# A change to a kernel

A Trainium2 kernel in raw Bass. Each change is traced through the code before it is run; then its result is given, and at the end why.

## The inputs

From the reference program:

~~~python
kernel_name = 'mk_pixart_seq_d2_seqx_r2_0ed7fa'
~~~

The reference program's inputs, by name, type and shape:

~~~text
x: float32 [8, 224, 512]
cond_1024: float32 [8, 512]
ctx_1024: float32 [8, 750, 512]
L0_xcond_ln1_w: float32 [1024, 512]
L0_xcond_ln1_b: float32 [1024]
L0_xcond_ln2_w: float32 [1024, 512]
L0_xcond_ln2_b: float32 [1024]
L0_xcond_ln3_w: float32 [1024, 512]
L0_xcond_ln3_b: float32 [1024]
L0_xcond_qkv_w: float32 [1536, 512]
L0_xcond_sa_out_w: float32 [512, 512]
L0_xcond_q_w: float32 [512, 512]
L0_xcond_k_w: float32 [512, 512]
L0_xcond_v_w: float32 [512, 512]
L0_xcond_ca_out_w: float32 [512, 512]
L0_xcond_ffn_w1: float32 [2048, 512]
L0_xcond_ffn_b1: float32 [2048]
L0_xcond_ffn_w2: float32 [512, 2048]
L0_xcond_ffn_b2: float32 [512]
L1_xcond_W_mod: float32 [512, 3072]
L1_xcond_b_mod: float32 [3072]
L1_xcond_W_qkv: float32 [512, 1536]
L1_xcond_b_qkv: float32 [1536]
L1_xcond_W_proj: float32 [512, 512]
L1_xcond_b_proj: float32 [512]
L1_xcond_W_qc: float32 [512, 512]
L1_xcond_b_qc: float32 [512]
L1_xcond_W_kvc: float32 [512, 1024]
L1_xcond_b_kvc: float32 [1024]
L1_xcond_W_cproj: float32 [512, 512]
L1_xcond_b_cproj: float32 [512]
L1_xcond_W_mlp1: float32 [512, 2048]
L1_xcond_b_mlp1: float32 [2048]
L1_xcond_W_mlp2: float32 [2048, 512]
L1_xcond_b_mlp2: float32 [512]
~~~

## The kernel

This version passes the check below. Parts that the changes do not touch are left out, as marked.

~~~python
from contextlib import ExitStack
import numpy as np
import concourse.bass as bass
from concourse import mybir
F32 = mybir.dt.float32
F32R = mybir.dt.float32r
BF16 = mybir.dt.bfloat16
ALU = mybir.AluOpType
ACT = mybir.ActivationFunctionType
AX = mybir.AxisListType
B, N, D = 8, 224, 512
NC = 750
H, HD = 16, 32
FF = 2048
P = 128
KT = D // P
TT, TP = 2, 112
HG = P // HD
NG = H // HG
SCALE = HD ** -0.5
STACK = 3 * HD
STACKM = STACK + 2
CHUNK = 1024
SWAP = [(i + HD // 2) % HD for i in range(HD)]
CREDIT = 16
class Tally:
    def __init__(self, sem):
        self.sem, self.base, self.per = sem, CREDIT, 0
    def at(self, rnd, n):
        return rnd * self.per + (self.base + n)
class Signals:
    def __init__(self, nc, ctx):
        def new(name):
            self.all[name] = Tally(ctx.enter_context(nc.semaphore(name)))
            return self.all[name]
# ... lines 36 to 53 left out
        self.stack_in0 = new("stack_in0")
        self.stack_in1 = new("stack_in1")
        self.x_out = new("x_out")
        self.two_waits = new("two_waits")
        self.stats = new("stats")
        self.ln_var = new("ln_var")
# ... lines 60 to 66 left out
        self.wk_free = new("wk_free")
# ... lines 68 to 73 left out
        self.f_flat = new("f_flat")
        self.f_hi = new("f_hi")
        self.f_lo = new("f_lo")
        self.max_full = new("max_full")
        self.max_free = new("max_free")
        self.m_top = new("m_top")
        self.m_ready = new("m_ready")
        self.shift_full = new("shift_full")
        self.shift_free = new("shift_free")
        self.s_full = new("s_full")
        self.s_free = new("s_free")
        self.av_done = new("av_done")
        self.e_sum = new("e_sum")
        self.sum_done = new("sum_done")
# ... lines 88 to 100 left out
    def plan(self, **per):
        for tally in self.all.values():
            tally.per = 0
        for name, n in per.items():
            self.all[name].per = n
    def close(self, once, rounds):
        for name, tally in self.all.items():
            tally.base += tally.per * (1 if name in once else rounds)
            tally.per = 0
ONCE = ("w_raw0", "w_raw1", "w_hi", "w_lo", "c_in", "const")
def f32(ap):
    return ap.bitcast(F32)
def three_passes(pe, out, w_hi, w_lo, x_hi, x_lo, first, last):
    pe.matmul(out, w_hi, x_hi, start=first, stop=False)
    pe.matmul(out, w_hi, x_lo, start=False, stop=False)
    return pe.matmul(out, w_lo, x_hi, start=False, stop=last)
def weight_chunks(w, hi, lo):
    rows, cols = w.shape
    wv = w.rearrange("(k p) n -> p k n", p=P)
    step = next(c for c in (CHUNK, 768, 512) if cols % c == 0)
    return [(wv[:, k, c:c + step], hi[:, k, c:c + step], lo[:, k, c:c + step])
            for k in range(rows // P) for c in range(0, cols, step)]
def weights_sync(sp, s, chunks, stage):
    for i, (raw, _, _) in enumerate(chunks):
        if i >= 2:
            sp.wait_ge(s.w_lo.sem, s.w_lo.at(0, i - 1))
        sp.dma_start(stage[:, i % 2, 0:raw.shape[1]], raw).then_inc((s.w_raw0, s.w_raw1)[i % 2].sem, 16)
def weights_scalar(act, s, chunks, stage):
    for i, (raw, hi, _) in enumerate(chunks):
        act.wait_ge((s.w_raw0, s.w_raw1)[i % 2].sem, (s.w_raw0, s.w_raw1)[i % 2].at(0, 16 * (i // 2 + 1)))
        act.activation(hi, stage[:, i % 2, 0:raw.shape[1]], ACT.Copy).then_inc(s.w_hi.sem, 1)
def weights_vector(dve, s, chunks, stage):
    for i, (raw, hi, lo) in enumerate(chunks):
        dve.wait_ge(s.w_hi.sem, s.w_hi.at(0, i + 1))
        dve.tensor_tensor(lo, stage[:, i % 2, 0:raw.shape[1]], f32(hi), ALU.subtract).then_inc(s.w_lo.sem, 1)
def weights_plan(chunks):
    n = len(chunks)
    return dict(w_raw0=16 * ((n + 1) // 2), w_raw1=16 * (n // 2), w_hi=n, w_lo=n)
def modulation(nc, s, t, io):
# ... lines 140 to 143 left out
    NV = len(chunks)
    with ExitStack() as ctx:
        def sb(name, shape, dt=F32):
            return ctx.enter_context(nc.sbuf_tensor(name, shape, dt))
# ... lines 148 to 151 left out
        ps_rows = ctx.enter_context(nc.psum_tensor("ps_rows", [B, 2, D], F32))
        ps_vec = ctx.enter_context(nc.psum_tensor("ps_vec", [P, NV, KT, B], F32))
# ... lines 154 to 175 left out
        def _(act):
            act.wait_ge(s.c_in.sem, s.c_in.at(0, 96))
            act.activation(cond[:, 1], cond[:, 1], ACT.Silu).then_inc(s.c_silu.sem, 1)
# ... lines 179 to 197 left out
        def _(dve):
            dve.wait_ge(s.c_in.sem, s.c_in.at(0, 96))
            for i in range(NV):
                dve.wait_ge(s.tr_full.sem, s.tr_full.at(0, i + 1))
                dve.tensor_tensor(rows[:, i, :], ps_rows[:, i % 2, :], bias[:, i, :], ALU.add).then_inc(s.tr_free.sem, 1)
            dve.wait_ge(s.mod_rows.sem, s.mod_rows.at(0, 1))
            for ln, sc, sh in ((0, 0, 1), (1, 2, 3), (2, 4, 5), (3, 7, 6), (5, 10, 9)):
                dve.tensor_scalar(t.mod[:, ln, 0], ps_vec[:, sc], 1.0, None, ALU.add)
                dve.tensor_copy(t.mod[:, ln, 1], ps_vec[:, sh])
            dve.memset(t.mod[:, 4, 0], 1.0)
            dve.memset(t.mod[:, 4, 1], 0.0)
            dve.drain()
        @block.gpsimd
        def _(pool):
            constants(pool, s, t)
    s.close((), 1)
CONSTS = 8
# ... lines 215 to 227 left out
def ln_vector_stats(dve, s, rnd, x, st, mv, tiles, pad, stats, var):
    for i in range(tiles):
        dve.bn_stats(st[:, i, :], x[:, i, :]).then_inc(stats.sem, 1)
    dve.wait_ge(stats.sem, stats.at(rnd, tiles))
    dve.tensor_copy(pad[:, 0:1], pad[:, 1:2])
    for i in range(tiles):
        dve.bn_aggr(mv[:, i, :], st[:, i, :]).then_inc(var.sem, 1)
def ln_pool_rstd(pool, s, rnd, mv, rs, eps, nh, tiles, var, rstd):
    pool.wait_ge(var.sem, var.at(rnd, tiles))
    pool.wait_ge(rstd.sem, rstd.at(rnd, 0))
    pool.tensor_tensor(rs[:, 0, :], mv[:, :, 1], eps, ALU.add).then_inc(rstd.sem, 1)
    pool.wait_ge(rstd.sem, rstd.at(rnd, 1))
    pool.tensor_tensor(rs[:, 1, :], rs[:, 0, :], nh, ALU.pow).then_inc(rstd.sem, 1)
def ln_vector_apply(dve, s, rnd, x, mv, rs, tiles, rstd, ready):
    dve.wait_ge(rstd.sem, rstd.at(rnd, 2))
    for i in range(tiles):
        dve.tensor_scalar(x[:, i, :], x[:, i, :], mv[:, i, 0:1], rs[:, 1, i:i + 1],
                          ALU.subtract, ALU.mult).then_inc(ready.sem, 1)
class Attention:
    def __init__(self, cross, layer):
        self.cross, self.layer = cross, layer
# ... lines 249 to 251 left out
        self.pairs = self.tiles // 2
        self.kcols = [(0, 376), (376, 750)] if cross else [(0, N)]
        self.fu = len(self.kcols) + 1
        self.mu = HG * (2 if cross else 1)
        self.gs = 1 if cross else 2
        self.fills = NG // self.gs // 2
        self.rope = layer == 0
        order = [("ctx", i) for i in range(8 if cross else 0)] + [("x", i) for i in range(2)]
# ... lines 260 to 262 left out
        cut = self.gs * self.fu
        self.front = order + f[:cut] + v + f[cut:]
        self.work = list(self.front)
        self.steps = [self.step(g) for g in range(NG)]
        for st in self.steps:
            self.work += [w for w in st if w[0] == "f"]
        self.work += [("y", i) for i in range(TT)]
        self.index = {w: i for i, w in enumerate(self.work)}
        assert len(self.work) % 2 == 0
        self.fn = {w: i for i, w in enumerate(w for w in self.work if w[0] == "f")}
    def step(self, g):
        m = [("m", g + 1, u) for u in range(self.mu)] if g + 1 < NG else []
        f = [("f", g + 2, u) for u in range(self.fu)] if self.cross and g + 2 < NG else []
        out = []
        for c in range(self.pairs):
            for j in range(HG):
                out.append(("s", g, c, j))
                if m and (not self.cross or j != 3):
                    out.append(m.pop(0))
            if c >= 1:
                out.append(("a", g, c - 1))
                if f:
                    out.append(f.pop(0))
        out += m + f
        if g + 1 < NG:
            out.append(("t", g + 1, 0))
        out.append(("a", g, self.pairs - 1))
        if g + 1 < NG:
            out.append(("t", g + 1, 1))
        out.append(("o", g))
        return out
    def first(self):
        return [("m", 0, u) for u in range(self.mu)] + [("t", 0, 0), ("t", 0, 1)]
    def events(self):
        return self.front + self.first() + [e for st in self.steps for e in st] + [("y", i) for i in range(TT)]
def attention_phase(nc, s, t, io, cross, layer, x_src, x_dst):
# ... lines 299 to 302 left out
    with ExitStack() as ctx:
        def sb(name, shape, dt=F32):
            return ctx.enter_context(nc.sbuf_tensor(f"{pre}{layer}_{name}", shape, dt))
        def psum(name, shape):
            return ctx.enter_context(nc.psum_tensor(f"{pre}{layer}_ps_{name}", shape, F32))
        names = dict(k="wk", q="wq", v="wv", o="wo")
        W = {}
# ... lines 310 to 323 left out
        stt, mv, rs = sb("st", [P, 8, 6]), sb("mv", [P, 8, 2]), sb("rs", [P, 2, 8])
# ... lines 325 to 339 left out
        fa, fs = sb("fa", [P, 2, wid]), sb("fs", [P, 2, wid]) if a.rope else None
# ... lines 341 to 343 left out
        mx, mhl = sb("mx", [TP, HG, TT]), sb("mhl", [TP, HG, TT, 2], BF16)
        mhf = sb("mhf", [TP, HG, TT])
        pt = sb("pt", [a.kp, 2, HG, 2, N])
        es = sb("es", [a.kp, HG, N])
# ... lines 348 to 355 left out
        ps_max = psum("max", [P, 2, 512])
# ... lines 357 to 359 left out
        def kstack(g, j, rows, c0, c1):
            if cross:
                return kst[0:rows, g % 2, j, c0:c1]
            return st2[0:rows, g // 2, 0, j, g % 2, c0:c1]
        def qstack(g, j, rows, c0, c1):
            if cross:
                return qst[0:rows, g % 2, j, c0:c1]
            return st2[0:rows, g // 2, 1, j, g % 2, c0:c1]
        def e_count(cs):
            g, c = divmod(cs, a.pairs)
            per = 2 * a.pairs - 1
            return g * per + (2 * c - 1 if c > 0 else 0)
        def f_width(u):
            return a.kcols[u][1] - a.kcols[u][0] if u < len(a.kcols) else N
        def f_dst(g, u, half):
            isq = u == a.fu - 1
            if not cross:
                return src[:, g // 2, 2 * isq + half, g % 2, :]
            return qsrc[:, half, :] if isq else ksrc[:, half, a.kcols[u][0]:a.kcols[u][1]]
        slots = 2
        dmas = 24 if cross else 12
# ... lines 381 to 384 left out
        s.plan(**weights_plan(chunks), x_in=16, res_in=16, ctx_in=16 * cross, gate_in=16 * gated,
             stack_in0=16 * dmas * a.fills, stack_in1=16 * dmas * a.fills, x_out=16,
# ... lines 387 to 392 left out
             m_top=NG, m_ready=NG, e_sum=NG * (2 * a.pairs - 1),
# ... lines 394 to 399 left out
        def _(sp):
# ... lines 401 to 417 left out
            with sp.Fori(0, B) as b:
                sp.wait_ge(s.wk_full.sem, s.wk_full.at(b, a.index[("x", 1)] + 1 - len(a.work)))
                sp.dma_start(xa[:], xv[b]).then_inc(s.x_in.sem, 16)
                if cross:
                    sp.wait_ge(s.wk_full.sem, s.wk_full.at(b, a.index[("ctx", 7)] + 1 - len(a.work)))
                    sp.dma_start(craw[:], io["ctx"][b].rearrange("(t p) d -> p t d", p=125)).then_inc(s.ctx_in.sem, 16)
                if gated:
                    sp.wait_ge(s.y_gate.sem, s.y_gate.at(b, 0))
                    sp.dma_start(gate[:], io["gates"][0, b].partition_broadcast(TP)).then_inc(s.gate_in.sem, 16)
                sp.wait_ge(s.x_out.sem, s.x_out.at(b, 0))
                sp.dma_start(res[:], xv[b]).then_inc(s.res_in.sem, 16)
                order = [0, 1, 2, 3] if cross else [0, 1]
                for i in order:
                    last_f = a.fn[("f", i if cross else 2 * i + 1, a.fu - 1)]
                    groups_done = i - 1 if cross else 2 * i - 2
                    sp.wait_ge(s.f_lo.sem, s.f_lo.at(b, last_f + 1))
                    sp.sem_inc(s.two_waits.sem, 1)
                    sp.wait_ge(s.s_full.sem, s.s_full.at(b, groups_done * HG * a.pairs))
                    sem = (s.stack_in0, s.stack_in1)[i % 2].sem
                    for j in range(HG):
                        r = slice(HD * j, HD * (j + 1))
                        if cross:
                            for row, kh, qh in ((0, 0, 0), (1, 0, 1), (2, 1, 0)):
                                to = slice(HD * row, HD * (row + 1))
                                sp.dma_start(f32(kst[to, i % 2, j, :]), f32(ksrc[r, kh, :])).then_inc(sem, 16)
                                sp.dma_start(f32(qst[to, i % 2, j, :]), f32(qsrc[r, qh, :])).then_inc(sem, 16)
                        else:
                            for row, kind in ((0, slice(0, 4, 2)), (1, slice(0, 4, 3)), (2, slice(1, 3, 1))):
                                to = slice(HD * row, HD * (row + 1))
                                sp.dma_start(f32(st2[to, i, :, j].rearrange("p a g n -> p a (g n)")),
                                             f32(src[r, i, kind].rearrange("p a g n -> p a (g n)"))).then_inc(sem, 16)
                sp.wait_ge(s.wk_free.sem, s.wk_free.at(b, len(a.work)))
                sp.dma_start(yv[b], res[:]).then_inc(s.x_out.sem, 16)
            sp.wait_ge(s.x_out.sem, s.x_out.at(B, 0))
        @block.tensor
        def _(pe):
            pe.wait_ge(s.w_lo.sem, s.w_lo.at(0, nchunks))
            pe.wait_ge(s.const.sem, s.const.at(0, 2))
            def batch(b):
                def bank(w):
                    i = a.index[w]
                    pe.wait_ge(s.wk_free.sem, s.wk_free.at(b, i - 1))
                    return wk[:, i % 2, :]
                def scores(g, c, j):
                    i = (g * a.pairs + c) * HG + j
                    if c == 0 and j in (0, 2):
                        pe.wait_ge(s.shift_free.sem, s.shift_free.at(b, 2 * g + j // 2 + 1))
                    pe.wait_ge(s.s_free.sem, s.s_free.at(b, i - 1))
                    for k in range(2):
                        kt = 2 * c + k
                        mm = pe.matmul(ps_s[0:a.kp, i % 2, k * N:(k + 1) * N],
                                       kstack(g, j, STACKM, kt * a.kp, (kt + 1) * a.kp),
                                       qstack(g, j, STACKM, 0, N), start=True, stop=True)
                    mm.then_inc(s.s_full.sem, 1)
                def values(g, c):
                    i = g * a.pairs + c
                    if c == 0:
                        pe.wait_ge(s.a_flat.sem, s.a_flat.at(b, g))
                    pe.wait_ge(s.s_free.sem, s.s_free.at(b, (i + 1) * HG))
                    for k in range(2):
                        for j in range(HG):
                            kt = 2 * c + k
                            h = g * HG + j
                            mm = pe.matmul(ps_o[HD * j:HD * (j + 1), 0:N], vt[:, kt, HD * h:HD * (h + 1)],
                                           pt[:, i % 2, j, k, :], start=(kt == 0), stop=(kt == a.tiles - 1))
                    mm.then_inc(s.av_done.sem, 1)
                def sums(g):
                    pe.wait_ge(s.e_sum.sem, s.e_sum.at(b, (g + 1) * (2 * a.pairs - 1)))
                    for j in range(HG):
                        mm = pe.matmul(ps_o[HD * j:HD * (j + 1), N:2 * N], t.ones[0:a.kp, 0:HD], es[:, j, :],
                                       start=True, stop=True)
                    mm.then_inc(s.sum_done.sem, 1)
                def maxima(g, u):
                    i = g * a.mu + u
                    if u == 0:
                        fill = (g // 2 if cross else 0) + 1
                        pe.wait_ge((s.stack_in0, s.stack_in1)[g % 2 if cross else g // 2].sem, (s.stack_in0, s.stack_in1)[g % 2 if cross else g // 2].at(b, 16 * dmas * fill))
                    if cross:
                        j, q = u // 2, u % 2
                        pe.wait_ge(s.max_free.sem, s.max_free.at(b, i))
                        for n, c0 in enumerate((0, NC - 376)):
                            mm = pe.matmul(ps_max[0:TP, n, 0:376], qstack(g, j, STACK, q * TP, (q + 1) * TP),
                                           kstack(g, j, STACK, c0, c0 + 376), start=True, stop=True)
                    else:
                        pe.wait_ge(s.max_free.sem, s.max_free.at(b, i - 1))
                        for q in range(TT):
                            mm = pe.matmul(ps_max[0:TP, i % 2, q * N:(q + 1) * N],
                                           qstack(g, u, STACK, q * TP, (q + 1) * TP),
                                           kstack(g, u, STACK, 0, N), start=True, stop=True)
                    mm.then_inc(s.max_full.sem, 1)
                def shifts(g, half):
                    if half == 0:
                        pe.wait_ge(s.m_ready.sem, s.m_ready.at(b, g + 1))
                    pe.wait_ge(s.shift_free.sem, s.shift_free.at(b, 2 * g + half))
                    for j in (2 * half, 2 * half + 1):
                        for q in range(TT):
                            c0 = (j % 2) * N + q * TP
                            mm = pe.matmul(ps_shift[STACK:STACKM, c0:c0 + TP], mhl[:, j, q, :],
                                           t.ident_bf[0:TP, 0:TP], start=True, stop=True)
                    mm.then_inc(s.shift_full.sem, 1)
                for e in a.events():
                    kind = e[0]
# ... lines 520 to 545 left out
                            pe.wait_ge(s.wk_free.sem, s.wk_free.at(b, a.index[("ctx", 7)] + 1))
# ... lines 547 to 557 left out
                        pe.wait_ge(s.wk_free.sem, s.wk_free.at(b, a.index[("ctx", 7)] + 1)) if cross else pe.wait_ge(s.xm_lo.sem, s.xm_lo.at(b, KT))
# ... lines 559 to 590 left out
        def _(dve):
# ... lines 592 to 596 left out
            def batch(b):
# ... lines 598 to 604 left out
                for e in a.events():
# ... lines 606 to 615 left out
                    elif kind == "x":
                        for kk in range(2):
                            k = 2 * e[1] + kk
                            dve.wait_ge(s.xm_lo.sem, s.xm_lo.at(b, k - 1))
                            dve.tensor_scalar(xm[:, k % 2, :], fr[:, kk * N:(kk + 1) * N],
                                                   t.mod[:, ln, 0, k, bass.ds(b, 1)], t.mod[:, ln, 1, k, bass.ds(b, 1)],
                                                   ALU.mult, ALU.add).then_inc((s.xm_ready, s.wk_free)[kk].sem, 1)
                    elif kind == "f":
                        _, g, u = e
                        n = a.fn[e]
                        isq = u == a.fu - 1
                        w = f_width(u)
                        c0 = 0 if isq else a.kcols[u][0]
                        dve.wait_ge(s.f_lo.sem, s.f_lo.at(b, n - 1))
                        if a.rope:
                            dve.tensor_tensor(fa[:, n % 2, 0:w], fr[:, 0:w], cos[:, c0:c0 + w], ALU.mult).then_inc(s.f_cos.sem, 1)
                            dve.stream_shuffle(fs[:, n % 2, 0:w], fr[:, 0:w], SWAP).then_inc(s.wk_free.sem, 1)
                        else:
                            bias = (bq if isq else bk)[:, g:g + 1]
                            dve.tensor_scalar(fa[:, n % 2, 0:w], fr[:, 0:w], bias, None, ALU.add).then_inc(s.wk_free.sem, 1)
                    elif kind == "v":
# ... lines 637 to 641 left out
                        else:
                            op = dve.tensor_copy(vt[:, i, :], fr[0:a.kp, :])
                        op.then_inc(s.wk_free.sem, 1)
                    elif kind == "m":
                        _, g, u = e
                        i = g * a.mu + u
                        dve.wait_ge(s.max_full.sem, s.max_full.at(b, i + 1))
                        if u == 0:
                            dve.wait_ge(s.m_ready.sem, s.m_ready.at(b, g))
                        if cross:
                            dve.tensor_reduce(mx[:, u // 2, u % 2:u % 2 + 1], ps_max[0:TP, :, 0:376], AX.XY,
                                              ALU.max).then_inc(s.max_free.sem, 1)
                        else:
                            dve.tensor_reduce(mx[:, u, :], ps_max[0:TP, i % 2, 0:2 * N].rearrange("p (a n) -> p a n", a=2),
                                              AX.X, ALU.max).then_inc(s.max_free.sem, 1)
                        if u == a.mu - 1:
                            dve.wait_ge(s.max_free.sem, s.max_free.at(b, i + 1))
                            dve.wait_ge(s.shift_full.sem, s.shift_full.at(b, 2 * g))
                            dve.tensor_copy(mhl[:, :, :, 0], mx[:]).then_inc(s.m_top.sem, 1)
                            dve.wait_ge(s.m_top.sem, s.m_top.at(b, g + 1))
                            dve.tensor_tensor(mhl[:, :, :, 1], mx[:], mhl[:, :, :, 0], ALU.subtract).then_inc(s.m_ready.sem, 1)
                    elif kind == "o":
                        g = e[1]
                        dve.wait_ge(s.sum_done.sem, s.sum_done.at(b, g + 1))
                        dve.wait_ge(s.a_lo.sem, s.a_lo.at(b, g))
                        dve.reciprocal(rec[:], ps_o[:, N:2 * N]).then_inc(s.a_rec.sem, 1)
# ... lines 668 to 688 left out
        def _(act):
            weights_scalar(act, s, chunks, stage)
            def batch(b):
                for e in a.events():
# ... lines 693 to 701 left out
                    elif kind == "x":
                        for kk in range(2):
# ... lines 704 to 706 left out
                            else:
                                act.wait_ge(s.wk_free.sem, s.wk_free.at(b, a.index[e] + 1))
                            act.activation(xh[:, k, :], xm[:, k % 2, :], ACT.Copy).then_inc(s.xm_hi.sem, 1)
                    elif kind == "f":
                        _, g, u = e
                        n = a.fn[e]
                        if u == 0:
                            if cross:
                                prev = g - 1 if g else 3
                                act.wait_ge((s.stack_in0, s.stack_in1)[prev % 2].sem, (s.stack_in0, s.stack_in1)[prev % 2].at(b, 16 * dmas * (prev // 2 + 1) - (0 if g else 16 * dmas * a.fills)))
                            elif g % 2 == 0:
                                act.wait_ge((s.stack_in0, s.stack_in1)[g // 2].sem, (s.stack_in0, s.stack_in1)[g // 2].at(b, 0))
                        act.wait_ge(s.f_flat.sem, s.f_flat.at(b, n + 1)) if a.rope else act.wait_ge(s.wk_free.sem, s.wk_free.at(b, a.index[e] + 1))
                        act.activation(f_dst(g, u, 0), fa[:, n % 2, 0:f_width(u)], ACT.Copy).then_inc(s.f_hi.sem, 1)
                    elif kind == "t":
                        _, g, half = e
                        act.wait_ge(s.shift_full.sem, s.shift_full.at(b, 2 * g + half + 1))
                        q = qst[STACK:STACKM, g % 2, 2 * half:2 * half + 2, :] if cross else \
                            st2[STACK:STACKM, g // 2, 1, 2 * half:2 * half + 2, g % 2, :]
                        act.activation(q, ps_shift[STACK:STACKM, 0:2 * N].rearrange("p (a n) -> p a n", a=2),
                                       ACT.Copy).then_inc(s.shift_free.sem, 1)
                    elif kind == "s":
                        _, g, c, j = e
                        cs = g * a.pairs + c
                        i = cs * HG + j
                        act.wait_ge(s.s_full.sem, s.s_full.at(b, i + 1))
                        if j == 0:
                            act.wait_ge(s.av_done.sem, s.av_done.at(b, cs - 1))
                            act.wait_ge(s.e_sum.sem, s.e_sum.at(b, e_count(cs - 1)))
                        act.activation(pt[:, cs % 2, j, :, :],
                                       ps_s[0:a.kp, i % 2, 0:2 * N].rearrange("p (a n) -> p a n", a=2),
                                       ACT.Exp, scale=SCALE).then_inc(s.s_free.sem, 1)
                    elif kind == "o":
                        g = e[1]
# ... lines 741 to 745 left out
        def _(pool):
            def batch(b):
# ... lines 748 to 751 left out
                for e in a.events():
                    kind = e[0]
                    if kind == "x":
                        for kk in range(2):
                            k = 2 * e[1] + kk
                            pool.wait_ge(s.xm_hi.sem, s.xm_hi.at(b, k + 1))
                            pool.tensor_tensor(xl[:, k, :], xm[:, k % 2, :], f32(xh[:, k, :]), ALU.subtract).then_inc(s.xm_lo.sem, 1)
                    elif kind == "f":
                        _, g, u = e
                        n = a.fn[e]
# ... lines 762 to 764 left out
                        if a.rope:
                            pool.wait_ge(s.wk_free.sem, s.wk_free.at(b, a.index[e] + 1))
                            pool.tensor_tensor(fs[:, n % 2, 0:w], fs[:, n % 2, 0:w], sin[:, c0:c0 + w], ALU.mult).then_inc(s.f_sin.sem, 1)
                            pool.wait_ge(s.f_sin.sem, s.f_sin.at(b, n + 1))
                            pool.tensor_tensor(fa[:, n % 2, 0:w], fa[:, n % 2, 0:w], fs[:, n % 2, 0:w], ALU.add).then_inc(s.f_flat.sem, 1)
                        pool.wait_ge(s.f_hi.sem, s.f_hi.at(b, n + 1))
                        pool.tensor_tensor(f_dst(g, u, 1), fa[:, n % 2, 0:w], f32(f_dst(g, u, 0)), ALU.subtract).then_inc(s.f_lo.sem, 1)
                    elif kind == "a":
                        _, g, c = e
                        cs = g * a.pairs + c
                        pool.wait_ge(s.s_free.sem, s.s_free.at(b, (cs + 1) * HG))
                        tile = [pt[:, cs % 2, :, k, :] for k in range(2)]
                        n = g * (2 * a.pairs - 1) + (2 * c - 1 if c else 0)
                        if c == 0:
                            pool.wait_ge(s.sum_done.sem, s.sum_done.at(b, g))
                            pool.tensor_tensor(es[:], tile[0], tile[1], ALU.add).then_inc(s.e_sum.sem, 1)
                        else:
                            for k in range(2):
                                pool.wait_ge(s.e_sum.sem, s.e_sum.at(b, n + k))
                                pool.tensor_tensor(es[:], es[:], tile[k], ALU.add).then_inc(s.e_sum.sem, 1)
                    elif kind == "o":
                        g = e[1]
                        pool.wait_ge(s.a_hi.sem, s.a_hi.at(b, g + 1))
                        pool.tensor_tensor(al[:, g, :], af[:], f32(ah[:, g, :]), ALU.subtract).then_inc(s.a_lo.sem, 1)
            with pool.Fori(0, B) as b:
                batch(b)
    s.close(ONCE, B)
def feed_forward(nc, s, t, io, layer, x_src, x_dst):
    ln = 3 * layer + 2
    PB = 2
    T4 = PB * TT
    M = PB * N
    FC = FF // P
    gated = layer == 1
    LAG = 2
    HS = 3
    with ExitStack() as ctx:
        def sb(name, shape, dt=F32):
            return ctx.enter_context(nc.sbuf_tensor(f"f{layer}_{name}", shape, dt))
# ... lines 804 to 808 left out
        stt, mv, rs = sb("st", [TP, T4, 6]), sb("mv", [TP, T4, 2]), sb("rs", [TP, 2, T4])
# ... lines 810 to 817 left out
        ps_u = ctx.enter_context(nc.psum_tensor(f"f{layer}_u", [P, 3, 512], F32))
        ps_t = ctx.enter_context(nc.psum_tensor(f"f{layer}_t", [P, 512], F32))
        ps_y = ctx.enter_context(nc.psum_tensor(f"f{layer}_y", [P, T4, 512], F32))
        R = B // PB
# ... lines 822 to 855 left out
                def up(f):
                    pe.wait_ge(s.g_flat.sem, s.g_flat.at(r, f - 2))
                    for k in range(KT):
                        c = slice(f * P, (f + 1) * P)
                        mm = three_passes(pe, ps_u[:, f % 3, 0:M], w1[0][:, k, c], w1[1][:, k, c],
                                          xh[:, k, :], xl[:, k, :], k == 0, k == KT - 1)
                    mm.then_inc(s.up_full.sem, 1)
                def down(f):
                    pe.wait_ge(s.g_lo.sem, s.g_lo.at(r, f + 1))
                    if f == 0:
                        pe.wait_ge(s.y_ready.sem, s.y_ready.at(r, 0))
                    for i in range(T4):
                        c = slice(i * TP, (i + 1) * TP)
                        mm = three_passes(pe, ps_y[0:TP, i, :], hh[:, f % HS, c], hl[:, f % HS, c],
                                          w2[0][:, f, :], w2[1][:, f, :], f == 0, f == FC - 1)
                        if f == FC - 1:
                            mm.then_inc(s.y_full.sem, 1)
                    if f < FC - 1:
                        mm.then_inc(s.down_done.sem, 1)
# ... lines 875 to 929 left out
        def _(pool):
            with pool.Fori(0, R) as r:
                ln_pool_rstd(pool, s, r, mv, rs, t.eps[0:TP, layer, 0:T4], t.neghalf[0:TP, 0:T4], T4, s.ln_var, s.rstd)
                for k in range(KT):
                    pool.wait_ge(s.xm_hi.sem, s.xm_hi.at(r, k + 1))
                    pool.tensor_tensor(xl[:, k, :], xm[:, k % 2, :], f32(xh[:, k, :]), ALU.subtract).then_inc(s.xm_lo.sem, 1)
    s.close(ONCE, R)
class Tables:
    def __init__(self, nc, ctx):
        def sb(name, shape, dt=F32):
            return ctx.enter_context(nc.sbuf_tensor(name, shape, dt))
        self.ident = sb("ident", [P, P])
        self.ident_bf = sb("ident_bf", [P, P], BF16)
        self.ones = sb("ones", [P, HD])
        self.neghalf = sb("neghalf", [P, 8])
        self.eps = sb("eps", [P, 2, 8])
        self.pad = sb("pad", [P, 2])
        self.mod = sb("mod", [P, 6, 2, KT, B])
# ... lines 948 to 953 left out
            def _(sp):
                for x in s.all.values():
                    sp.sem_inc(x.sem, CREDIT)
# ... lines 957 to 963 left out
def rope_tables():
    half = HD // 2
    inv = (np.float32(1.0) / np.float32(10000.0) ** (np.arange(half, dtype=np.float32) / np.float32(half))).astype(np.float32)
    ang = (np.arange(NC, dtype=np.float32)[:, None] * inv[None, :]).astype(np.float32)
    c, s = np.cos(ang).T.astype(np.float32), np.sin(ang).T.astype(np.float32)
    return np.tile(np.concatenate([c, c]), (HG, 1)), np.tile(np.concatenate([-s, s]), (HG, 1))
def kernel(**inputs):
# ... lines 971 to 993 left out
    io = {k: nc.dram_tensor(k, v.shape, F32, kind="ExternalInput").ap() for k, v in arrays.items()}
    io["out"] = nc.dram_tensor("out", (B, N, D), F32, kind="ExternalOutput").ap()
    for k in ("x1", "x2", "x3"):
        io[k] = nc.dram_tensor(k, (B, N, D), F32, kind="Internal").ap()
    io["gates"] = nc.dram_tensor("gates", (2, B, D), F32, kind="Internal").ap()
# ... lines 999 to 1002 left out
~~~

## The check

Each version is built for the chip and then run in the instruction-level simulator with its race detector on. The run must end, and the outputs must be finite and agree with the reference within bounds. A version can fail by a data race, a semaphore race, a deadlock, NaN or inf, wrong values, a read of memory that it has not written, or a refusal by the build. The simulator fills memory that was never written with NaN and refuses most reads of bytes that still belong to an earlier tile.

## Change 1, to the kernel above

~~~diff
--- before.py
+++ after.py
@@ -51,8 +51,10 @@
         self.res_in = new("res_in")
         self.ctx_in = new("ctx_in")
         self.gate_in = new("gate_in")
-        self.stack_in0 = new("stack_in0")
-        self.stack_in1 = new("stack_in1")
+        self.k_in0 = new("k_in0")
+        self.k_in1 = new("k_in1")
+        self.q_in0 = new("q_in0")
+        self.q_in1 = new("q_in1")
         self.x_out = new("x_out")
         self.two_waits = new("two_waits")
         self.stats = new("stats")
@@ -76,6 +78,7 @@
         self.f_lo = new("f_lo")
         self.max_full = new("max_full")
         self.max_free = new("max_free")
+        self.m_rows = new("m_rows")
         self.m_top = new("m_top")
         self.m_ready = new("m_ready")
         self.shift_full = new("shift_full")
@@ -252,7 +255,7 @@
         self.pairs = self.tiles // 2
         self.kcols = [(0, 376), (376, 750)] if cross else [(0, N)]
         self.fu = len(self.kcols) + 1
-        self.mu = HG * (2 if cross else 1)
+        self.mu = HG * (4 if cross else 1)
         self.gs = 1 if cross else 2
         self.fills = NG // self.gs // 2
         self.rope = layer == 0
@@ -261,40 +264,42 @@
         f = [("f", g, u) for g in groups for u in range(self.fu)]
         v = [("v", i) for i in range(self.tiles)]
         cut = self.gs * self.fu
-        self.front = order + f[:cut] + v + f[cut:]
-        self.work = list(self.front)
+        h = [("h", *w[1:]) for w in f]
+        if cross:
+            m = [("m", 0, u) for u in range(self.mu)]
+            self.front = order + f[:3] + h[:3] + v[:3]
+            for i in range(3):
+                self.front += [f[3 + i], h[3 + i], v[3 + i]]
+            self.front += m[:8] + [("t", 0, 0)] + m[8:]
+        else:
+            self.front = order + f[:cut] + h[:cut] + v + f[cut:] + h[cut:] + [("m", 0, u) for u in range(self.mu)] + [("t", 0, 0)]
         self.steps = [self.step(g) for g in range(NG)]
-        for st in self.steps:
-            self.work += [w for w in st if w[0] == "f"]
-        self.work += [("y", i) for i in range(TT)]
+        self.body = self.front + [e for st in self.steps for e in st] + [("y", i) for i in range(TT)]
+        self.work = [e for e in self.body if e[0] in ("ctx", "x", "f", "v", "y")]
         self.index = {w: i for i, w in enumerate(self.work)}
         assert len(self.work) % 2 == 0
-        self.fn = {w: i for i, w in enumerate(w for w in self.work if w[0] == "f")}
+        self.fn = {w[1:]: i for i, w in enumerate(w for w in self.work if w[0] == "f")}
     def step(self, g):
-        m = [("m", g + 1, u) for u in range(self.mu)] if g + 1 < NG else []
-        f = [("f", g + 2, u) for u in range(self.fu)] if self.cross and g + 2 < NG else []
-        out = []
-        for c in range(self.pairs):
-            for j in range(HG):
-                out.append(("s", g, c, j))
-                if m and (not self.cross or j != 3):
-                    out.append(m.pop(0))
-            if c >= 1:
-                out.append(("a", g, c - 1))
-                if f:
-                    out.append(f.pop(0))
-        out += m + f
-        if g + 1 < NG:
-            out.append(("t", g + 1, 0))
-        out.append(("a", g, self.pairs - 1))
-        if g + 1 < NG:
-            out.append(("t", g + 1, 1))
-        out.append(("o", g))
-        return out
-    def first(self):
-        return [("m", 0, u) for u in range(self.mu)] + [("t", 0, 0), ("t", 0, 1)]
+        more = g + 1 < NG
+        m = [("m", g + 1, u) for u in range(self.mu)] if more else []
+        s = [[("s", g, c, j) for j in range(HG)] for c in range(self.pairs)]
+        e = [("e", g, c) for c in range(self.pairs)]
+        v = [("a", g, c) for c in range(self.pairs)]
+        o = [("o", g), ("d", g)]
+        if not self.cross:
+            out = s[0][:2] + [("t", g, 1)] + m[:1] + s[0][2:3] + m[1:2] + s[0][3:] + m[2:3] + e + m[3:] + v
+            return out + ([("t", g + 1, 0)] if more else []) + o
+        deep = g + 2 < NG
+        f = [("f", g + 2, u) for u in range(3)] if deep else [None] * 3
+        h = [("h", g + 2, u) for u in range(3)] if deep else [None] * 3
+        out = s[0][:2] + [("t", g, 1)] + s[0][2:] + [f[0]] + s[1] + [e[0], v[0], f[1]] + s[2] + [e[1], v[1]]
+        out += m[:2] + [h[0]] + m[2:4] + [e[2], v[2], h[1], f[2]] + m[4:7] + [o[0]] + m[7:8]
+        if more:
+            out += [("t", g + 1, 0)]
+        out += m[8:10] + [o[1], h[2]] + m[10:]
+        return [x for x in out if x]
     def events(self):
-        return self.front + self.first() + [e for st in self.steps for e in st] + [("y", i) for i in range(TT)]
+        return self.body
 def attention_phase(nc, s, t, io, cross, layer, x_src, x_dst):
     a = Attention(cross, layer)
     ln = 3 * layer + int(cross)
@@ -342,7 +347,7 @@
             cos, sin = sb("cos", [P, a.keys]), sb("sin", [P, a.keys])
         vt = sb("vt", [a.kp, a.tiles, D])
         mx, mhl = sb("mx", [TP, HG, TT]), sb("mhl", [TP, HG, TT, 2], BF16)
-        mhf = sb("mhf", [TP, HG, TT])
+        mx2 = sb("mx2", [TP, HG, TT, 2]) if cross else None
         pt = sb("pt", [a.kp, 2, HG, 2, N])
         es = sb("es", [a.kp, HG, N])
         rec, af = sb("rec", [P, N]), sb("af", [P, N])
@@ -369,6 +374,17 @@
             g, c = divmod(cs, a.pairs)
             per = 2 * a.pairs - 1
             return g * per + (2 * c - 1 if c > 0 else 0)
+        def sum_pair(eng, b, g, c):
+            cs = g * a.pairs + c
+            eng.wait_ge(s.s_free.sem, s.s_free.at(b, (cs + 1) * HG))
+            tile = [pt[:, cs % 2, :, k, :] for k in range(2)]
+            if c == 0:
+                eng.wait_ge(s.sum_done.sem, s.sum_done.at(b, g))
+                eng.tensor_tensor(es[:], tile[0], tile[1], ALU.add).then_inc(s.e_sum.sem, 1)
+            else:
+                for k in range(2):
+                    eng.wait_ge(s.e_sum.sem, s.e_sum.at(b, e_count(cs) + k))
+                    eng.tensor_tensor(es[:], es[:], tile[k], ALU.add).then_inc(s.e_sum.sem, 1)
         def f_width(u):
             return a.kcols[u][1] - a.kcols[u][0] if u < len(a.kcols) else N
         def f_dst(g, u, half):
@@ -377,20 +393,20 @@
                 return src[:, g // 2, 2 * isq + half, g % 2, :]
             return qsrc[:, half, :] if isq else ksrc[:, half, a.kcols[u][0]:a.kcols[u][1]]
         slots = 2
-        dmas = 24 if cross else 12
+        dmas = 12
         nchunks = len(chunks)
         nf = NG * a.fu
         gated = biased and not cross
         cn = biased and cross
         s.plan(**weights_plan(chunks), x_in=16, res_in=16, ctx_in=16 * cross, gate_in=16 * gated,
-             stack_in0=16 * dmas * a.fills, stack_in1=16 * dmas * a.fills, x_out=16,
+             k_in0=16 * dmas * a.fills, k_in1=16 * dmas * a.fills, q_in0=16 * dmas * a.fills * cross, q_in1=16 * dmas * a.fills * cross, x_out=16,
              wk_full=len(a.work), wk_free=len(a.work), max_full=NG * a.mu, max_free=NG * a.mu,
              s_full=NG * HG * a.pairs, s_free=NG * HG * a.pairs, shift_full=NG * 2, shift_free=NG * 2,
              av_done=NG * a.pairs, sum_done=NG, stats=TT, ln_var=TT, rstd=2, xn_ready=TT,
              cstats=6 * cn, cvar=6 * cn, crstd=2 * cn, cn_ready=6 * cn,
              xm_ready=KT // 2, xm_hi=KT, xm_lo=KT, cx_hi=8 * cross,
              f_cos=nf * a.rope, f_sin=nf * a.rope, f_flat=nf * a.rope, f_hi=nf, f_lo=nf,
-             m_top=NG, m_ready=NG, e_sum=NG * (2 * a.pairs - 1),
+             m_top=2 * NG, m_ready=2 * NG, m_rows=2 * NG * cross, e_sum=NG * (2 * a.pairs - 1),
              a_rec=NG, a_flat=NG, a_hi=NG, a_lo=NG, y_mid=TT * biased, y_gate=TT * gated,
              c_in=16 * 6, const=2)
         block = ctx.enter_context(nc.Block())
@@ -428,20 +444,31 @@
                 sp.dma_start(res[:], xv[b]).then_inc(s.res_in.sem, 16)
                 order = [0, 1, 2, 3] if cross else [0, 1]
                 for i in order:
-                    last_f = a.fn[("f", i if cross else 2 * i + 1, a.fu - 1)]
-                    groups_done = i - 1 if cross else 2 * i - 2
-                    sp.wait_ge(s.f_lo.sem, s.f_lo.at(b, last_f + 1))
-                    sp.sem_inc(s.two_waits.sem, 1)
-                    sp.wait_ge(s.s_full.sem, s.s_full.at(b, groups_done * HG * a.pairs))
-                    sem = (s.stack_in0, s.stack_in1)[i % 2].sem
-                    for j in range(HG):
-                        r = slice(HD * j, HD * (j + 1))
-                        if cross:
-                            for row, kh, qh in ((0, 0, 0), (1, 0, 1), (2, 1, 0)):
+                    if cross:
+                        done = s.s_full.at(b, (i - 1) * HG * a.pairs)
+                        sp.wait_ge(s.f_lo.sem, s.f_lo.at(b, a.fn[(i, 1)] + 1))
+                        sp.sem_inc(s.two_waits.sem, 1)
+                        sp.wait_ge(s.s_full.sem, done)
+                        sem = (s.k_in0, s.k_in1)[i % 2].sem
+                        for j in range(HG):
+                            r = slice(HD * j, HD * (j + 1))
+                            for row, kh in ((0, 0), (1, 0), (2, 1)):
                                 to = slice(HD * row, HD * (row + 1))
                                 sp.dma_start(f32(kst[to, i % 2, j, :]), f32(ksrc[r, kh, :])).then_inc(sem, 16)
+                        sp.wait_ge(s.f_lo.sem, s.f_lo.at(b, a.fn[(i, 2)] + 1))
+                        sem = (s.q_in0, s.q_in1)[i % 2].sem
+                        for j in range(HG):
+                            r = slice(HD * j, HD * (j + 1))
+                            for row, qh in ((0, 0), (1, 1), (2, 0)):
+                                to = slice(HD * row, HD * (row + 1))
                                 sp.dma_start(f32(qst[to, i % 2, j, :]), f32(qsrc[r, qh, :])).then_inc(sem, 16)
-                        else:
+                    else:
+                        sp.wait_ge(s.f_lo.sem, s.f_lo.at(b, a.fn[(2 * i + 1, 1)] + 1))
+                        sp.sem_inc(s.two_waits.sem, 1)
+                        sp.wait_ge(s.s_full.sem, s.s_full.at(b, (2 * i - 2) * HG * a.pairs))
+                        sem = (s.k_in0, s.k_in1)[i].sem
+                        for j in range(HG):
+                            r = slice(HD * j, HD * (j + 1))
                             for row, kind in ((0, slice(0, 4, 2)), (1, slice(0, 4, 3)), (2, slice(1, 3, 1))):
                                 to = slice(HD * row, HD * (row + 1))
                                 sp.dma_start(f32(st2[to, i, :, j].rearrange("p a g n -> p a (g n)")),
@@ -489,25 +516,24 @@
                     mm.then_inc(s.sum_done.sem, 1)
                 def maxima(g, u):
                     i = g * a.mu + u
+                    slot, fill = (g % 2, g // 2 + 1) if cross else (g // 2, 1)
                     if u == 0:
-                        fill = (g // 2 if cross else 0) + 1
-                        pe.wait_ge((s.stack_in0, s.stack_in1)[g % 2 if cross else g // 2].sem, (s.stack_in0, s.stack_in1)[g % 2 if cross else g // 2].at(b, 16 * dmas * fill))
+                        pe.wait_ge((s.k_in0, s.k_in1)[slot].sem, (s.k_in0, s.k_in1)[slot].at(b, 16 * dmas * fill))
+                        if cross:
+                            pe.wait_ge((s.q_in0, s.q_in1)[slot].sem, (s.q_in0, s.q_in1)[slot].at(b, 16 * dmas * fill))
+                    pe.wait_ge(s.max_free.sem, s.max_free.at(b, i - 1))
                     if cross:
-                        j, q = u // 2, u % 2
-                        pe.wait_ge(s.max_free.sem, s.max_free.at(b, i))
-                        for n, c0 in enumerate((0, NC - 376)):
-                            mm = pe.matmul(ps_max[0:TP, n, 0:376], qstack(g, j, STACK, q * TP, (q + 1) * TP),
-                                           kstack(g, j, STACK, c0, c0 + 376), start=True, stop=True)
+                        j, q, c0 = u // 4, u // 2 % 2, (0, NC - 376)[u % 2]
+                        mm = pe.matmul(ps_max[0:TP, i % 2, 0:376], qstack(g, j, STACK, q * TP, (q + 1) * TP),
+                                       kstack(g, j, STACK, c0, c0 + 376), start=True, stop=True)
                     else:
-                        pe.wait_ge(s.max_free.sem, s.max_free.at(b, i - 1))
                         for q in range(TT):
                             mm = pe.matmul(ps_max[0:TP, i % 2, q * N:(q + 1) * N],
                                            qstack(g, u, STACK, q * TP, (q + 1) * TP),
                                            kstack(g, u, STACK, 0, N), start=True, stop=True)
                     mm.then_inc(s.max_full.sem, 1)
                 def shifts(g, half):
-                    if half == 0:
-                        pe.wait_ge(s.m_ready.sem, s.m_ready.at(b, g + 1))
+                    pe.wait_ge(s.m_ready.sem, s.m_ready.at(b, 2 * g + half + 1))
                     pe.wait_ge(s.shift_free.sem, s.shift_free.at(b, 2 * g + half))
                     for j in (2 * half, 2 * half + 1):
                         for q in range(TT):
@@ -622,7 +648,7 @@
                                                    ALU.mult, ALU.add).then_inc((s.xm_ready, s.wk_free)[kk].sem, 1)
                     elif kind == "f":
                         _, g, u = e
-                        n = a.fn[e]
+                        n = a.fn[e[1:]]
                         isq = u == a.fu - 1
                         w = f_width(u)
                         c0 = 0 if isq else a.kcols[u][0]
@@ -646,20 +672,26 @@
                         _, g, u = e
                         i = g * a.mu + u
                         dve.wait_ge(s.max_full.sem, s.max_full.at(b, i + 1))
-                        if u == 0:
-                            dve.wait_ge(s.m_ready.sem, s.m_ready.at(b, g))
+                        half, nth = 2 * u // a.mu, 2 * g + 2 * u // a.mu
+                        last = (u + 1) % (a.mu // 2) == 0
                         if cross:
-                            dve.tensor_reduce(mx[:, u // 2, u % 2:u % 2 + 1], ps_max[0:TP, :, 0:376], AX.XY,
+                            dve.tensor_reduce(mx2[:, u // 4, u // 2 % 2, u % 2:u % 2 + 1], ps_max[0:TP, i % 2, 0:376], AX.X,
                                               ALU.max).then_inc(s.max_free.sem, 1)
                         else:
                             dve.tensor_reduce(mx[:, u, :], ps_max[0:TP, i % 2, 0:2 * N].rearrange("p (a n) -> p a n", a=2),
                                               AX.X, ALU.max).then_inc(s.max_free.sem, 1)
-                        if u == a.mu - 1:
+                        if last:
+                            hs = slice(2 * half, 2 * half + 2)
                             dve.wait_ge(s.max_free.sem, s.max_free.at(b, i + 1))
-                            dve.wait_ge(s.shift_full.sem, s.shift_full.at(b, 2 * g))
-                            dve.tensor_copy(mhl[:, :, :, 0], mx[:]).then_inc(s.m_top.sem, 1)
-                            dve.wait_ge(s.m_top.sem, s.m_top.at(b, g + 1))
-                            dve.tensor_tensor(mhl[:, :, :, 1], mx[:], mhl[:, :, :, 0], ALU.subtract).then_inc(s.m_ready.sem, 1)
+                            if cross:
+                                dve.tensor_tensor(mx[:, hs, :], mx2[:, hs, :, 0], mx2[:, hs, :, 1], ALU.max).then_inc(s.m_rows.sem, 1)
+                                dve.wait_ge(s.m_rows.sem, s.m_rows.at(b, nth + 1))
+                            dve.wait_ge(s.shift_full.sem, s.shift_full.at(b, nth - 1))
+                            dve.tensor_copy(mhl[:, hs, :, 0], mx[:, hs, :]).then_inc(s.m_top.sem, 1)
+                            dve.wait_ge(s.m_top.sem, s.m_top.at(b, nth + 1))
+                            dve.tensor_tensor(mhl[:, hs, :, 1], mx[:, hs, :], mhl[:, hs, :, 0], ALU.subtract).then_inc(s.m_ready.sem, 1)
+                    elif kind == "e" and e[2] in (0, a.pairs - 1):
+                        sum_pair(dve, b, e[1], e[2])
                     elif kind == "o":
                         g = e[1]
                         dve.wait_ge(s.sum_done.sem, s.sum_done.at(b, g + 1))
@@ -707,16 +739,17 @@
                             else:
                                 act.wait_ge(s.wk_free.sem, s.wk_free.at(b, a.index[e] + 1))
                             act.activation(xh[:, k, :], xm[:, k % 2, :], ACT.Copy).then_inc(s.xm_hi.sem, 1)
-                    elif kind == "f":
+                    elif kind == "h":
                         _, g, u = e
-                        n = a.fn[e]
-                        if u == 0:
-                            if cross:
+                        n = a.fn[e[1:]]
+                        if cross:
+                            if u != 1:
                                 prev = g - 1 if g else 3
-                                act.wait_ge((s.stack_in0, s.stack_in1)[prev % 2].sem, (s.stack_in0, s.stack_in1)[prev % 2].at(b, 16 * dmas * (prev // 2 + 1) - (0 if g else 16 * dmas * a.fills)))
-                            elif g % 2 == 0:
-                                act.wait_ge((s.stack_in0, s.stack_in1)[g // 2].sem, (s.stack_in0, s.stack_in1)[g // 2].at(b, 0))
-                        act.wait_ge(s.f_flat.sem, s.f_flat.at(b, n + 1)) if a.rope else act.wait_ge(s.wk_free.sem, s.wk_free.at(b, a.index[e] + 1))
+                                filled = ((s.k_in0, s.k_in1), None, (s.q_in0, s.q_in1))[u][prev % 2]
+                                act.wait_ge(filled.sem, filled.at(b, 16 * dmas * (prev // 2 + 1) - (0 if g else 16 * dmas * a.fills)))
+                        elif g % 2 == 0 and u == 0:
+                            act.wait_ge((s.k_in0, s.k_in1)[g // 2].sem, (s.k_in0, s.k_in1)[g // 2].at(b, 0))
+                        act.wait_ge(s.f_flat.sem, s.f_flat.at(b, n + 1)) if a.rope else act.wait_ge(s.wk_free.sem, s.wk_free.at(b, a.index[("f", g, u)] + 1))
                         act.activation(f_dst(g, u, 0), fa[:, n % 2, 0:f_width(u)], ACT.Copy).then_inc(s.f_hi.sem, 1)
                     elif kind == "t":
                         _, g, half = e
@@ -736,7 +769,7 @@
                         act.activation(pt[:, cs % 2, j, :, :],
                                        ps_s[0:a.kp, i % 2, 0:2 * N].rearrange("p (a n) -> p a n", a=2),
                                        ACT.Exp, scale=SCALE).then_inc(s.s_free.sem, 1)
-                    elif kind == "o":
+                    elif kind == "d":
                         g = e[1]
                         act.wait_ge(s.a_flat.sem, s.a_flat.at(b, g + 1))
                         act.activation(ah[:, g, :], af[:], ACT.Copy).then_inc(s.a_hi.sem, 1)
@@ -758,7 +791,7 @@
                             pool.tensor_tensor(xl[:, k, :], xm[:, k % 2, :], f32(xh[:, k, :]), ALU.subtract).then_inc(s.xm_lo.sem, 1)
                     elif kind == "f":
                         _, g, u = e
-                        n = a.fn[e]
+                        n = a.fn[e[1:]]
                         isq = u == a.fu - 1
                         w = f_width(u)
                         c0 = 0 if isq else a.kcols[u][0]
@@ -767,22 +800,14 @@
                             pool.tensor_tensor(fs[:, n % 2, 0:w], fs[:, n % 2, 0:w], sin[:, c0:c0 + w], ALU.mult).then_inc(s.f_sin.sem, 1)
                             pool.wait_ge(s.f_sin.sem, s.f_sin.at(b, n + 1))
                             pool.tensor_tensor(fa[:, n % 2, 0:w], fa[:, n % 2, 0:w], fs[:, n % 2, 0:w], ALU.add).then_inc(s.f_flat.sem, 1)
+                    elif kind == "h":
+                        _, g, u = e
+                        n = a.fn[e[1:]]
                         pool.wait_ge(s.f_hi.sem, s.f_hi.at(b, n + 1))
-                        pool.tensor_tensor(f_dst(g, u, 1), fa[:, n % 2, 0:w], f32(f_dst(g, u, 0)), ALU.subtract).then_inc(s.f_lo.sem, 1)
-                    elif kind == "a":
-                        _, g, c = e
-                        cs = g * a.pairs + c
-                        pool.wait_ge(s.s_free.sem, s.s_free.at(b, (cs + 1) * HG))
-                        tile = [pt[:, cs % 2, :, k, :] for k in range(2)]
-                        n = g * (2 * a.pairs - 1) + (2 * c - 1 if c else 0)
-                        if c == 0:
-                            pool.wait_ge(s.sum_done.sem, s.sum_done.at(b, g))
-                            pool.tensor_tensor(es[:], tile[0], tile[1], ALU.add).then_inc(s.e_sum.sem, 1)
-                        else:
-                            for k in range(2):
-                                pool.wait_ge(s.e_sum.sem, s.e_sum.at(b, n + k))
-                                pool.tensor_tensor(es[:], es[:], tile[k], ALU.add).then_inc(s.e_sum.sem, 1)
-                    elif kind == "o":
+                        pool.tensor_tensor(f_dst(g, u, 1), fa[:, n % 2, 0:f_width(u)], f32(f_dst(g, u, 0)), ALU.subtract).then_inc(s.f_lo.sem, 1)
+                    elif kind == "e" and e[2] not in (0, a.pairs - 1):
+                        sum_pair(pool, b, e[1], e[2])
+                    elif kind == "d":
                         g = e[1]
                         pool.wait_ge(s.a_hi.sem, s.a_hi.at(b, g + 1))
                         pool.tensor_tensor(al[:, g, :], af[:], f32(ah[:, g, :]), ALU.subtract).then_inc(s.a_lo.sem, 1)
~~~

### Trace

1. The hunks in order.
   - Signals: `stack_in0/1` become `k_in0/1` and `q_in0/1`; `m_rows` is new.
   - `Attention`: cross `mu` goes from 8 to 16. New event kinds "h", "e" and "d". `front`, `step`, `body` and `work` are rebuilt, and `fn` is keyed by `(g, u)`.
   - Buffers: `mhf` is dropped; `mx2` [112, 4, 2, 2] is added for cross.
   - `sum_pair` is shared by vector and pool, and both increment `e_sum`.
   - Plan: `dmas = 12`; `m_top` and `m_ready` become 8 a round; `m_rows` is 8 for cross.
   - SP: k and q stack copies are signalled apart.
   - PE: `maxima` uses one `ps_max` bank a unit in cross; `shifts` waits on `m_ready` per half.
   - Vector: "m" closes per half; "e" does the first and last sums.
   - Scalar: the hi copy moves from "f" to "h"; `ah` moves from "o" to "d".
   - Pool: the lo subtract moves from "f" to "h", the rope part stays under "f", middle sums go to "e", and `al` goes to "d".

2. Counts. Work items in cross: 8 + 2 + 12 + 6 + 2 = 30. In self: 2 + 8 + 2 + 2 = 14. Both are even, so the assert holds. `f` numbers run 0..11 in cross and 0..7 in self.

3. Stack DMAs. Cross i=0 waits `f_lo` at `a.fn[(0,1)]+1` = 2, then `s_full` at -12, which is group 2 of the previous round, the last reader of slot 0. It posts 12 copies on `k_in0`, then waits `f_lo` 3 for q. i=2 waits `f_lo` 8 and `s_full` 12, so group 0 has been read. A fill is 16*12 = 192, and `maxima` waits 192 or 384. A second fill is issued only after group g-2's scores, which follow the wait on the first fill. No mixing of fills is found.

4. Does "h" protect `ksrc` and `qsrc`? u=0 waits k of `prev`, u=2 waits q of `prev`. u=1 writes columns already covered by the u=0 wait, since each k copy reads the whole row. For g=0, prev=3 gives 384 - 384 = 0, the end of the last round. Closed by `filled.at(b, ...)`.

5. Maxima. In cross, unit i writes bank `i % 2` after `max_free` i-1, so reduce i-2 is done. 64 units a round is even, so the parity carries over. Half 0 closes at u=7 (`nth` = 2g) and half 1 at u=15 (`nth` = 2g+1). The `shift_full` wait of `nth - 1` = 2(g-1)+half+1 says that the shifts of (g-1, half) have read that half of `mhl`. The removed `m_ready` wait guarded `mx`. The rewrite in the next group now comes after vector waits on `m_top` or `max_free` raised behind the earlier reader, on a queue that the Trainium skill's PSUM page calls strict FIFO. No fault is found there.

6. `e_sum` from two engines. Cross, per group: vector makes count 1, pool makes 2 and 3, vector makes 4 and 5. Each waits for the previous count through `e_count(cs) + k`, and c=0 waits `sum_done`. Only one increment is ever possible at a time. In self, `pairs` is 1 and vector does it alone.

7. Now the f/h split. Does the new event order let the two-slot `fa` ring move? The self front is `order + f[:cut] + h[:cut] + v + ...` with `cut = gs * fu` = 2 * 2 = 4. Pool and vector therefore meet f0 f1 f2 f3, then h0 h1 h2 h3.

   Vector, "f": `dve.wait_ge(s.f_lo.sem, s.f_lo.at(b, n - 1))` protects `fa[:, n % 2]`.
   - n=0 needs -1 and n=1 needs 0; both pass, since `base` starts at CREDIT, which SP adds.
   - n=2 needs `f_lo` at 1, meaning one lo subtract of this round.

   `f_lo` is now raised only in pool's "h" branch, after `f_hi`.

8. Where is pool then? With `a.rope` (`self.rope = layer == 0`) pool still works under "f": `pool.wait_ge(s.wk_free.sem, s.wk_free.at(b, a.index[e] + 1))`, then the sin product and the add.
   - f0 and f1: vector shuffles into `fs` and raises `wk_free`; pool finishes both and raises `f_flat` to 2.
   - f2: pool waits for `wk_free` at index(f2)+1. Only vector's `stream_shuffle` for f2 raises that count, and it stands behind vector's `f_lo` wait for 1.
   - `f_lo` 1 comes from pool's h0, which stands behind pool's f2 and f3 in its queue.

   Vector waits for pool's h0, and pool waits for vector's f2. Can the scalar engine break it? Scalar at h0 waits `f_flat` 1, which is met, and raises `f_hi` to 1. But it does not raise `f_lo`, and pool never reaches h0 to use `f_hi`.

9. Could some credit hide the cycle? `at(0, 1)` is `base + 1`, while `plan` and `close` keep `base` equal to the value at the phase's start. So the count is exactly one short, with no slack. Could `wk_free` reach index(f2)+1 some other way? Its later increments belong to items after f2 in vector's own stream, or to `wk` items whose matmul comes after f2 in `work`. PE is also held at `bank`, since an item two after f2 needs f2's free.

   In the old order pool did f0's subtract inside the "f" branch, before f1 and f2, so `f_lo` reached 1 before vector needed it. Moving the subtract behind four f events removes that.

10. Cross, layer 0, has the same shape: `f[:3] + h[:3]` puts f2 before h0 with the same two slots. In layer 1 rope is off, pool does nothing under "f", and scalar's h0 needs only `wk_free` of f0, so that order runs. The layer 0 calls lie in left-out `build` lines. But `rope` only has a use at layer 0, and `cos`, `sin` and the `eps` table for two layers exist for it.

11. Remaining places. `sums` stays under an event whose PE line is left out. "d" on scalar waits `a_flat` g+1 from vector's "o", and pool's "d" follows it, with no cycle. `t(g,1)` stands before score j=2, which needs `shift_free` 2g+2.

12. Ranking. The one fault found is the cycle of steps 7 to 9. It is met on every schedule, in the first round of the first rope attention phase, before any output is written. Nothing earlier in the changed code gives a race or a build refusal. The forecast is that vector and pool stop on each other at f2 and the run does not end.

Verdict before the run: it deadlocks (chance of passing: 3 in 100).

### Result

The version deadlocked.

~~~text
DeadlockException: Deadlock detected!
simulate(): machine quiescent with 33 timeline(s) still parked — deadlock:
  core 0 I-1126: parked on SemWait { wait: SyncWait { sync_type: semaphore, id: 141, ant_name: Some("f_lo"), wait_mode: sem_ge_reg, wait_value: None, wait_reg: Some("DVE_tmp_1123") }, receive_overhead_ns: 7 }
  core 0 I-1399: parked on SemWait { wait: SyncWait { sync_type: semaphore, id: 139, ant_name: Some("f_flat"), wait_mode: sem_ge_reg, wait_value: None, wait_reg: Some("Activation_tmp_1396") }, receive_overhead_ns: 8 }
  core 0 I-1596: parked on SemWait { wait: SyncWait { sync_type: semaphore, id: 132, ant_name: Some("wk_free"), wait_mode: sem_ge_reg, wait_value: None, wait_reg: Some("Pool_tmp_1593") }, receive_overhead_ns: 35 }
  core 0 I-428: parked on SemWait { wait: SyncWait { sync_type: semaphore, id: 141, ant_name: Some("f_lo"), wait_mode: sem_ge_reg, wait_value: None, wait_reg: Some("SP_tmp_425") }, receive_overhead_ns: 0 }
  core 0 I-570: parked on SemWait { wait: SyncWait { sync_type: semaphore, id: 132, ant_name: Some("wk_free"), wait_mode: sem_ge_reg, wait_value: None, wait_reg: Some("PE_tmp_567") }, receive_overhead_ns: 29 }
[cut]
~~~

## Trying a fix

Steps 7 to 10 found this fault. `DVE_tmp_1123` parks on `f_lo`, `Pool_tmp_1593` on `wk_free`: the f2 cycle. `Activation_tmp_1396` on `f_flat` fits scalar at h2. A repair must put h(n-2) before f(n) in both fronts; the steps already do so.

~~~diff
--- before.py
+++ after.py
@@ -268,10 +268,11 @@
         if cross:
             m = [("m", 0, u) for u in range(self.mu)]
-            self.front = order + f[:3] + h[:3] + v[:3]
+            self.front = order + f[:2] + h[:2] + f[2:3] + h[2:3] + v[:3]
             for i in range(3):
                 self.front += [f[3 + i], h[3 + i], v[3 + i]]
             self.front += m[:8] + [("t", 0, 0)] + m[8:]
         else:
-            self.front = order + f[:cut] + h[:cut] + v + f[cut:] + h[cut:] + [("m", 0, u) for u in range(self.mu)] + [("t", 0, 0)]
+            fh = [w for i in range(0, len(f), 2) for w in f[i:i + 2] + h[i:i + 2]]
+            self.front = order + fh[:2 * cut] + v + fh[2 * cut:] + [("m", 0, u) for u in range(self.mu)] + [("t", 0, 0)]
         self.steps = [self.step(g) for g in range(NG)]
         self.body = self.front + [e for st in self.steps for e in st] + [("y", i) for i in range(TT)]
~~~

Pool now meets h0 and h1 before f2, so `f_lo` reaches 1 and 2 before vector needs them for the two `fa` slots. The order of work items, `index` and `fn` stays the same, so no count moves. The cross steps already place h0 and h1 before their third f. The risk left is a second fault in the rebuilt steps, or in left-out branches, that the early stop hid. Chance of passing: 82 in 100.

The patched version passed the check.

The run confirms that the new front order ends the deadlock, with outputs inside bounds; the patched version was not run on a chip. The patch cures the fault. It adds slightly more order than needed: f2 requires only h0, yet h1 also precedes it on pool. "A repair must put h(n-2) before f(n)" is too strong, since deeper `fa` and `fs` rings with a matching wait would also serve where SBUF has room for them.

## Why change 1 failed

The code decides it: each engine runs its stream in order, so a wait needs an increment that is not queued behind that same wait, directly or through another engine. Before the change, pool's lo subtract stood in its own "f" event, ahead of the next f. The Trainium skill's page on debugging hangs names unsatisfiable semaphore waits as a cause, so a chip would hang too (not run).

The trace in hindsight. One detail is false: step 10 says that the `eps` table exists for rope, but the code passes it to `ln_pool_rstd` for the layer norm. Step 10's "needs only `wk_free` of f0" also passes over the wait of h0 on a k stack semaphore at count 0, which is met in the first round. Steps 7 and 8 decided it. Step 8 stops the scalar engine at `f_hi` 1; followed further, it reaches 2 and parks on `f_flat` 3. The message shows the semaphore but not the count, which is held in a register. Step 10 inferred that a rope phase runs, since the `build` lines are left out; the park on `f_flat`, planned as `nf * a.rope`, settles that. Its claim that change 1's order runs in layer 1 was not tested alone. The patched version keeps the hunks that steps 3 to 6 closed, which supports those readings in the simulator only. Step 11's `sums` event rests on left-out lines.

To carry over. When one event is split so that the increment freeing a ring slot moves to a later event, walk each engine's queue from every use of the slot to its next reuse, and check that the increment does not stand behind work that waits for that reuse, directly or through another engine.
